# A change to a kernel

A Trainium2 kernel in Tile for eight cores. Each change is traced through the code before it is run; then its result is given, and at the end why.

## The inputs

From the reference program:

~~~python
kernel_name = 'mk_seq_preln_d1_jaxref_r2_cf2009'
~~~

The reference program's inputs, by name, type and shape, before any split over the cores:

~~~text
L0_attn_x: bfloat16 [2, 4096, 512]
L0_attn_Wk: bfloat16 [512, 512]
L0_attn_Wr: bfloat16 [512, 512]
L0_attn_Wo: bfloat16 [512, 512]
L0_attn_time_decay: bfloat16 [512]
L0_attn_time_first: bfloat16 [512]
L0_ffn_gamma1: bfloat16 [512]
L0_ffn_Wq: bfloat16 [512, 512]
L0_ffn_bq: bfloat16 [512]
L0_ffn_Wdown: bfloat16 [512, 64]
L0_ffn_bdown: bfloat16 [64]
L0_ffn_Wup: bfloat16 [64, 1024]
L0_ffn_bup: bfloat16 [1024]
L0_ffn_Wo: bfloat16 [512, 512]
L0_ffn_bo: bfloat16 [512]
L0_ffn_gamma2: bfloat16 [512]
L0_ffn_Wg: bfloat16 [512, 8]
L0_ffn_bg: bfloat16 [8]
L0_ffn_We: bfloat16 [8, 512, 512]
~~~

## The kernel

This version passes the check below. Parts that the changes do not touch are left out, as marked.

~~~python
import math
import numpy as np
import concourse.bass as bass
import concourse.tile as tile
from concourse import mybir
from concourse.masks import make_identity
from concourse.kernels.custom_comms.mesh import tile_mesh_allgather_device
BF = mybir.dt.bfloat16
F32 = mybir.dt.float32
A = mybir.AluOpType
AF = mybir.ActivationFunctionType
AX = mybir.AxisListType
P = 128
D = 512
KT = 4
N = 1024
NT = 8
CH = 512
NQ = N // CH
H = 16
HD = 32
E = 8
GROUP = [list(range(8))]
def input_shard_spec():
    return {"L0_attn_x": ("core_a", None, None)}
def kernel(tc, ins, outs):
    nc = tc.nc
    V, S, G, T = nc.vector, nc.scalar, nc.gpsimd, nc.tensor
# ... lines 29 to 52 left out
    def after(later, earlier):
        tc.add_manual_dep(later.ins, earlier.ins.name,
                          mybir.DependencyInfo(mybir.DependencyClass.NoSync, mybir.DependencyReason.DATA),
                          reason="activation table order")
    with tc.tile_pool(name="cst", bufs=1) as cst, \
            tc.tile_pool(name="wkv", bufs=2) as wkv, \
            tc.tile_pool(name="pmp", bufs=2, space=bass.MemoryType.PSUM) as pmp, \
            tc.tile_pool(name="mmp", bufs=4, space=bass.MemoryType.PSUM) as mmp, \
            tc.tile_pool(name="tpp", bufs=2, space=bass.MemoryType.PSUM) as tpp:
        def mm(name="mm"):
            return mmp.tile([P, 512], F32, name=name, tag="mm")
        def tp(name="tp"):
            return tpp.tile([P, 4, P], BF, name=name, tag="tp")
        xt = cst.tile([P, NT, D], BF, name="xt")
# ... lines 67 to 69 left out
        def load_x(q, j0, j1):
            nc.sync.dma_start(out=xt[:, 4 * q + j0:4 * q + j1, :],
                              in_=xv[q, bass.ds(c4, 1), :, j0:j1, :].rearrange("o p r d -> p (o r) d"))
        for j0, j1 in ((0, 1), (1, 2)):
            load_x(0, j0, j1)
        ident = cst.tile([P, P], BF, name="ident")
        make_identity(nc, ident[:])
        kball = cst.tile([P, KT, N], BF, name="kball")
        vball = cst.tile([P, KT, N], BF, name="vball")
        kb = [kball[:, m, :] for m in range(KT)]
        vb = [vball[:, m, :] for m in range(KT)]
        wt = cst.tile([P, KT, CH], F32, name="wt")
        npm = cst.tile([P, KT], F32, name="npm")
        th1 = [cst.tile([P, N], BF, name=f"th{m}") for m in range(KT)]
        WoT = cst.tile([P, KT, D], BF, name="WoT")
        Wq = cst.tile([P, KT, D], BF, name="Wq")
        Wdn = cst.tile([P, KT, 64], BF, name="Wdn")
        Wup = cst.tile([65, 2 * D], BF, name="Wup")
        Wo4 = cst.tile([P, H, D], BF, name="Wo4")
        We = cst.tile([P, E, KT, D], BF, name="We")
        Wg = cst.tile([P, KT, E], BF, name="Wg")
        vecs = cst.tile([P, 4, KT], BF, name="vecs")
        w = cst.tile([P, KT], F32, name="w")
        uw = cst.tile([P, KT], F32, name="uw")
        g1 = cst.tile([P, KT], F32, name="g1")
        bqz = cst.tile([P, D], BF, name="bqz")
        ones = cst.tile([P, P], BF, name="ones")
        g2 = cst.tile([P, KT], F32, name="g2")
        bdn = cst.tile([64, 1], BF, name="bdn")
        bo_bc = cst.tile([P, D], BF, name="bo_bc")
        bg_bc = cst.tile([P, E], BF, name="bg_bc")
        coefs = cst.tile([P, NQ, 3, 16], F32, name="coefs")
        kc = cst.tile([P, 8], F32, name="kc")
        one32 = cst.tile([P, 32], BF, name="one32")
        mAt = cst.tile([2, P], BF, name="mAt")
        mBt = cst.tile([2, 512], BF, name="mBt")
        pab = [cst.tile([P, 3, KT], F32, name=f"pab{q}") for q in range(NQ)]
        dw = cst.tile([P, NQ, 16, KT], F32, name="dw")
        sm = [cst.tile([P, 3, KT], F32, name=f"sm{q}") for q in range(NQ)]
        sm_all = [cst.tile([P, 8, 3 * KT], F32, name=f"sm_all{q}") for q in range(NQ)]
        latT = cst.tile([65, CH], BF, name="latT")
        with tc.tile_pool(name="sa", bufs=1) as sa, tc.tile_pool(name="sa2", bufs=2) as sa2:
            wk_raw = sa.tile([P, KT, D], BF, name="wk_raw")
            wr_raw = sa.tile([P, KT, D], BF, name="wr_raw")
            wo_raw = sa.tile([P, KT, D], BF, name="wo_raw")
# ... lines 115 to 126 left out
            G.memset(bqz[:], 0.0)
            nc.sync.dma_start(out=bqz[0:1, :], in_=ins["L0_ffn_bq"].rearrange("(o f) -> o f", o=1))
            nc.sync.dma_start(out=bdn[:], in_=ins["L0_ffn_bdown"].rearrange("(p o) -> p o", o=1))
            nc.sync.dma_start(out=bo_bc[:], in_=ins["L0_ffn_bo"].rearrange("(o f) -> o f", o=1).to_broadcast([P, D]))
# ... lines 131 to 133 left out
            for r in range(4):
                nc.sync.dma_start(out=Wo4[32 * r:32 * r + 32, :, :], in_=ins["L0_ffn_Wo"].rearrange("(h d) f -> d h f", d=HD))
            nc.sync.dma_start(out=Wg[:], in_=ins["L0_ffn_Wg"].rearrange("(k p) e -> p k e", p=P))
            G.memset(kc[:, 0:1], 1e-5)
            G.memset(kc[:, 2:3], 1e-6)
            G.memset(kc[:, 3:4], -0.5)
            G.memset(one32[:], 1.0)
            G.memset(ones[:], 1.0)
            G.memset(latT[64:65, :], 1.0)
            WkT = sa.tile([P, KT, D], BF, name="WkT")
            WrT = sa.tile([P, KT, D], BF, name="WrT")
            def wtrans(dst, raw, k, ev):
                t = mmp.tile([P, KT, P], BF, name="wtr", tag="mm")
                for m in range(KT):
                    T.transpose(t[:, m, :], raw[:, m, P * k:P * k + P], ident[:])
                (S.copy if ev is S else V.tensor_copy)(dst[:, k, :], t[:].rearrange("p a b -> p (a b)"))
            xnT = sa.tile([P, KT, N], BF, name="xnT")
            mv = sa.tile([P, NT, 2], F32, name="mv")
            rs = sa.tile([P, NT], F32, name="rs")
            ve = sa.tile([P, NT], F32, name="ve")
            xns = {}
            def ln_stat(i):
                st = sa2.tile([P, 6], F32, name="st")
                eg = V
                eg.bn_stats(st[:], xt[:, i, :])
                eg.bn_aggr(mv[:, i, :], st[:])
            def ln_rstd(i0):
                sl = slice(i0, i0 + 2)
                S.activation(ve[:, sl], mv[:, sl, 1], AF.Ln, bias=kc[:, 0:1])
                S.activation(rs[:, sl], ve[:, sl], AF.Exp, scale=-0.5)
            def ln_norm(i):
                xns[i] = sa.tile([P, D], BF, name=f"xn{i}") if i >= 4 else sa2.tile([P, D], BF, name="xn")
                (G if i >= 4 else V).tensor_scalar(xns[i][:], xt[:, i, :], mv[:, i, 0:1], rs[:, i:i + 1], A.subtract, A.mult)
            def ln_tr(i):
                t = tp()
                for k in range(KT):
                    T.transpose(t[:, k, :], xns[i][:, P * k:P * k + P], ident[:])
                (S.copy if i >= 4 else V.tensor_copy)(xnT[:, :, P * i:P * i + P], t[:])
            def kr_mm(q, m, wT):
                ps_ = mm("pk")
                for k in range(KT):
                    T.matmul(ps_[:], lhsT=wT[:, k, P * m:P * m + P], rhs=xnT[:, k, CH * q:CH * q + CH],
                             start=(k == 0), stop=(k == KT - 1))
                return ps_
            def gate(q, m):
                cs = slice(CH * q, CH * q + CH)
                tf = sa.tile([P, CH], F32, name=f"tf{m}") if q else sa2.tile([P, CH], F32, name="tf")
                S.activation(tf[:], vb[m][:, cs], AF.Exp, scale=-1.0)
                return tf
            def gate1(q, m, tf):
                G.tensor_scalar(th1[m][:, CH * q:CH * q + CH], tf[:], 1e7, 1.0, A.min, A.add)
            def summ(q, m, k_):
                s = wkv.tile([P, CH], F32, name="s", tag="al")
                first = V.tensor_tensor_reduce(s[:], wt[:, m, :], k_, 1.0, -3e38, A.add, A.max, accum_out=sm[q][:, 0, m:m + 1])
                V.tensor_scalar(npm[:, m:m + 1], sm[q][:, 0, m:m + 1], -1.0, None, A.mult)
                es = wkv.tile([P, CH], BF, name="es", tag="rc")
                S.activation(es[:], s[:], AF.Exp, bias=npm[:, m:m + 1], accum_out=sm[q][:, 2, m:m + 1])
                return s, es, first
            def summ_a(q, m, s, es):
                return V.scalar_tensor_tensor(s[:], es[:], 1.0, vb[m][:, CH * q:CH * q + CH], A.mult, A.mult,
                                       accum_out=sm[q][:, 1, m:m + 1])
            def exchange(q):
                tile_mesh_allgather_device(tc, sm_all[q][:], sm[q][:].rearrange("p a b -> p (a b)"),
                                           "R p f -> S p R f", replica_groups=GROUP, stream=f"sum{q}")
            qq = cst.tile([P, 16, KT], F32, name="qq")
            qa = cst.tile([P, 16, KT], F32, name="qa")
            def carry_p(q):
                nb = 8 * (q + 1)
                for j in range(q + 1):
                    V.tensor_tensor(qq[:, 8 * j:8 * j + 8], sm_all[j][:].rearrange("p r (a m) -> p r a m", a=3)[:, :, 0, :],
                                    dw[:, q, 8 * j:8 * j + 8], A.add)
                V.tensor_reduce(pab[q][:, 0, :], qq[:, 0:nb].rearrange("p r m -> p m r"), AX.X, A.max)
                V.tensor_tensor(qq[:, 0:nb], qq[:, 0:nb], pab[q][:, 0:1, :].to_broadcast([P, nb, KT]), A.subtract)
                S.activation(qq[:, 0:nb], qq[:, 0:nb], AF.Exp)
            def carry_ab(q):
                nb = 8 * (q + 1)
                V.tensor_tensor(qq[:, 0:nb], qq[:, 0:nb], coefs[:, q, 2, 0:nb].unsqueeze(2).to_broadcast([P, nb, KT]), A.mult)
                for a_ in (1, 2):
                    for j in range(q + 1):
                        V.tensor_tensor(qa[:, 8 * j:8 * j + 8], qq[:, 8 * j:8 * j + 8],
                                        sm_all[j][:].rearrange("p r (a m) -> p r a m", a=3)[:, :, a_, :], A.mult)
                    V.tensor_reduce(pab[q][:, a_, :], qa[:, 0:nb].rearrange("p r m -> p m r"), AX.X, A.add)
            st_ = [dict(x1=[], zb=[], h2T=[None] * 4, gbc=[None] * 4, xz=[None] * 4) for _ in range(NQ)]
            oTs = [cst.tile([P, KT, CH], BF, name="oT", tag="oT") for q in range(1)] * NQ
            def wkv_1(q, m, wk):
                pf = wkv.tile([P, CH + 1], F32, name="pf")
# ... lines 220 to 223 left out
                dl = wkv.tile([P, CH], BF, name="dl")
                V.scalar_tensor_tensor(dl[:], k_, w[:, m:m + 1], pf[:, 0:CH], A.subtract, A.subtract)
                yield 0.65
                X = wkv.tile([P, 3, CH], BF, name="X")
# ... lines 228 to 230 left out
                be = wkv.tile([P, 2, CH], BF, name="be")
                S.activation(be[:], X[:, 1:3, :], AF.Exp)
                al = wkv.tile([P, CH], F32, name="al")
                S.activation(al[:], X[:, 0, :], AF.Exp)
                wk[m] = [al, be]
                yield 0.7
            def wkv_2(q, m, wk):
                al, be = wk[m]
                v_ = vb[m][:, CH * q:CH * q + CH]
                af = wkv.tile([P, CH + 1], BF, name="af")
                bf = wkv.tile([P, CH + 1], BF, name="bf")
                bv = wkv.tile([P, CH], BF, name="bv")
                ev = wkv.tile([P, CH], BF, name="ev")
                (G if q else V).tensor_tensor(ev[:], be[:, 1, :], v_, A.mult)
                V.tensor_tensor(bv[:], be[:, 0, :], v_, A.mult)
                for j_, t_ in ((1, af), (2, bf)):
                    V.tensor_copy(t_[:, 0:1], pab[q][:, j_, m:m + 1])
                V.tensor_tensor_scan(bf[:, 1:], al[:], be[:, 0, :], pab[q][:, 2, m:m + 1], A.mult, A.add)
                dn = wkv.tile([P, CH], BF, name="dn")
                (V if (q, m) == (0, 3) else G).tensor_tensor(dn[:], be[:, 1, :], bf[:, 0:CH], A.add)
                (V if (q, m) == (0, 3) else G).tensor_tensor(dn[:], dn[:], th1[m][:, CH * q:CH * q + CH], A.mult)
                yield 1.7
                V.tensor_tensor_scan(af[:, 1:], al[:], bv[:], pab[q][:, 1, m:m + 1], A.mult, A.add)
                yield 1.2
                V.tensor_tensor(ev[:], ev[:], af[:, 0:CH], A.add)
                if (q, m) == (0, 3):
                    al = wkv.tile([P, CH], F32, name="al")
                S.activation(al[:], dn[:], AF.Ln)
                rc = wkv.tile([P, CH], BF, name="rc")
# ... lines 260 to 262 left out
            def wkv_3(q, m, wk):
                ev, rc = wk[m]
                V.tensor_tensor(oTs[q][:, m, :], ev[:], rc[:], A.mult)
                yield 0.5
            def wkv_all(q):
                wk = {}
                for st, m in ((1, 0), (1, 1), (2, 0), (1, 2), (2, 1), (3, 0), (1, 3), (2, 2), (3, 1), (2, 3), (3, 2), (3, 3)):
                    yield from {1: wkv_1, 2: wkv_2, 3: wkv_3}[st](q, m, wk)
            def run(g):
                for _ in g:
                    pass
            def gfold(k):
                G.tensor_scalar(Wg[:, k, :], Wg[:, k, :], g2[:, k:k + 1], None, A.mult)
                for eh in range(2):
                    G.tensor_scalar(We[:, 4 * eh:4 * eh + 4, k, :], We[:, 4 * eh:4 * eh + 4, k, :], g2[:, k:k + 1], None, A.mult)
            iota_i = sa.tile([P, CH], mybir.dt.int32, name="iota_i")
            iota_f = sa.tile([P, CH], F32, name="iota_f")
            ET = mybir.EngineType
            with tc.manual_schedule(engines={ET.PE, ET.Activation, ET.DVE, ET.Pool}):
# ... lines 282 to 317 left out
                ln_norm(5)
                fill = [lambda: (ln_stat(6), ln_stat(7), ln_rstd(6)), lambda: (ln_norm(6), ln_norm(7)),
                        lambda: None, lambda: None]
                prev = None
                for m in range(KT):
                    pk = kr_mm(0, m, WkT)
                    pr = kr_mm(0, m, WrT)
                    s, es, _ = summ(0, m, pk[:])
                    S.copy(vb[m][:, 0:CH], pr[:])
                    S.copy(kb[m][:, 0:CH], pk[:])
                    if prev:
                        summ_a(0, *prev)
                    fill[m]()
                    prev = (m, s, es)
                sa_last = summ_a(0, *prev)
                for q in range(NQ):
                    V.tensor_tensor(dw[:, q], coefs[:, q, 0, :].unsqueeze(2).to_broadcast([P, 16, KT]),
                                    w[:].unsqueeze(1).to_broadcast([P, 16, KT]), A.mult)
                    V.tensor_tensor(dw[:, q], dw[:, q], coefs[:, q, 1, :].unsqueeze(2).to_broadcast([P, 16, KT]), A.add)
                exchange(0)
                for e in range(E):
                    wd = nc.sync.dma_start(out=We[:, e], in_=ins["L0_ffn_We"][e].rearrange("(k p) f -> p k f", p=P))
                    tc.add_manual_dep(wd.ins, sa_last.ins.name,
                                      mybir.DependencyInfo(mybir.DependencyClass.Sync, mybir.DependencyReason.DATA),
                                      reason="expert weights load behind the carry exchange")
                def kr1(m):
                    pk = kr_mm(1, m, WkT)
                    pr = kr_mm(1, m, WrT)
                    S.copy(kb[m][:, CH:2 * CH], pk[:])
                    S.copy(vb[m][:, CH:2 * CH], pr[:])
                for i in range(4, 8):
                    ln_tr(i)
                carry_p(0)
                kr1(0)
                gate1(0, 0, gate(0, 0))
                gate1(0, 1, gate(0, 1))
                def fold(k):
                    S.activation(Wq[:, k, :], Wq[:, k, :], AF.Identity, scale=g1[:, k:k + 1])
                    S.activation(Wdn[:, k, :], Wdn[:, k, :], AF.Identity, scale=g1[:, k:k + 1])
                s1 = {}
                run(wkv_1(0, 0, s1))
                carry_ab(0)
                kr1(1)
                run(wkv_1(0, 1, s1))
# ... lines 362 to 384 left out
                run(wkv_3(0, 3, s1))
                for m in range(KT):
                    gate1(1, m, tf1[m])
                for k in range(KT - 1):
                    gfold(k)
                G.tensor_scalar(Wg[:, 3, :], Wg[:, 3, :], g2[:, 3:4], None, A.mult)
        with tc.tile_pool(name="c1", bufs=1, reuse_waits="tile") as c1, tc.tile_pool(name="c2", bufs=2, reuse_waits="tile") as c2, \
                tc.tile_pool(name="c4", bufs=4, reuse_waits="tile") as c4, tc.tile_pool(name="c6", bufs=6, reuse_waits="tile") as c6:
            def front_a(q, hk):
                hT = c1.tile([P, KT, CH], BF, name="hT", tag="hTet")
                x1s, zbs = st_[q]['x1'], st_[q]['zb']
                st_[q]['hT'] = hT
                pos = [mm("po") for r in range(4)]
                lis, mvs = {}, {}
                for m in range(KT):
                    if m == KT - 1:
                        hk("am")
                    for r in range(4):
                        T.matmul(pos[r][:], lhsT=oTs[q][:, m, P * r:P * r + P], rhs=WoT[:, m, :], start=(m == 0),
                                 stop=(m == KT - 1), skip_group_check=True)
                        if m == 0:
                            T.matmul(pos[r][:], lhsT=ident[:], rhs=xt[:, 4 * q + r, :], start=False, stop=False,
                                     skip_group_check=True)
                def stat(r):
                    po = pos[r]
                    x1 = c1.tile([P, D], BF, name=f"x1_{r}")
                    S.copy(x1[:], po[:])
                    st = c2.tile([P, 6], F32, name="st2")
                    V.bn_stats(st[:], po[:])
                    mv2 = c1.tile([P, 2], F32, name=f"mv2_{r}")
                    V.bn_aggr(mv2[:], st[:])
                    li = c1.tile([P, 2], F32, name=f"li_{r}")
                    V.tensor_scalar(li[:, 0:1], mv2[:, 1:2], 1e-5, None, A.add)
                    V.tensor_scalar(li[:, 1:2], mv2[:, 1:2], 1.0 + 1e-6, 1e-11, A.mult, A.add)
                    x1s.append(x1)
                    lis[r], mvs[r] = li, mv2
                def rstd(r):
                    S.activation(lis[r][:], lis[r][:], AF.Ln)
                    S.activation(lis[r][:], lis[r][:], AF.Exp, scale=-0.5)
                def norm(r):
                    hh = c2.tile([P, D], BF, name="hh")
                    V.tensor_scalar(hh[:], x1s[r][:], mvs[r][:, 0:1], lis[r][:, 1:2], A.subtract, A.mult)
                    t = tp()
                    for k in range(KT):
                        T.transpose(t[:, k, :], hh[:, P * k:P * k + P], ident[:])
                    ts_[r] = t
                def out(r):
                    S.copy(hT[:, :, P * r:P * r + P], ts_[r][:])
                ts_ = {}
                hk("a0")
                stat(0)
                stat(1)
                stat(2)
                rstd(0)
                norm(0)
                hk("n0")
                stat(3)
                rstd(1)
                norm(1)
                hk("n1")
                rstd(2)
                out(0)
                norm(2)
                hk("n2")
                rstd(3)
                out(1)
                norm(3)
                hk("n3")
                out(2)
                out(3)
                st_[q]["nrm"] = (mvs, lis)
            def front_z(q):
                x1s, zbs = st_[q]['x1'], st_[q]['zb']
                mvs, lis = st_[q]["nrm"]
                for r in range(4):
                    zb = c1.tile([P, D], BF, name=f"zb_{r}")
                    V.tensor_scalar(zb[:], x1s[r][:], mvs[r][:, 0:1], lis[r][:, 0:1], A.subtract, A.mult)
                    (V if q else G).tensor_tensor(zb[:], zb[:], bo_bc[:], A.add)
                    zbs.append(zb)
            def front_b(q, hk):
                hT = st_[q]["hT"]
                pl = mm("pl")
                for k in range(KT):
                    T.matmul(pl[0:64, :], lhsT=Wdn[:, k, :], rhs=hT[:, k, :], start=(k == 0), stop=(k == KT - 1))
                S.activation(latT[0:64, :], pl[0:64, :], AF.Identity, bias=bdn[:])
                q4 = c1.tile([P, P, H], BF, name="q4", tag="q4o4")
                k4 = c1.tile([P, P, H], BF, name="k4")
                v4 = c1.tile([P, P, H], BF, name="v4", tag="v4ex")
                vt = c1.tile([P, P * H], BF, name="vt")
                def q_mm(hg):
                    pq = mm("pq") if q else pmp.tile([P, D], F32, name="pq", tag="pm")
                    for hh_ in range(4):
                        h = 4 * hg + hh_
                        for k in range(KT):
                            for r in range(4):
                                T.matmul(pq[32 * r:32 * r + 32, P * hh_:P * hh_ + P],
                                         lhsT=Wq[:, k, HD * h:HD * h + HD], rhs=hT[:, k, P * r:P * r + P],
                                         start=(k == 0), stop=False, tile_position=(0, 32 * r), skip_group_check=True)
                        for r in range(4):
                            T.matmul(pq[32 * r:32 * r + 32, P * hh_:P * hh_ + P], lhsT=bqz[:, HD * h:HD * h + HD], rhs=ones[:],
                                     start=False, stop=True, tile_position=(0, 32 * r), skip_group_check=True)
                    return pq
                def evac(dst, hg, ps_, eng=S.copy):
                    eng(dst[:].rearrange("p t h -> p h t")[:, 4 * hg:4 * hg + 4, :], ps_[:].rearrange("p (h t) -> p h t", h=4))
                hk("bl")
                pq0 = q_mm(0)
                hk("bq")
                evac(q4, 0, pq0)
                hk("be")
                for hg in range(4):
                    pv = mm("pv4")
                    for hh_ in range(4):
                        h = 4 * hg + hh_
                        for c in range(4):
                            T.matmul(pv[32 * c:32 * c + 32, P * hh_:P * hh_ + P],
                                     lhsT=Wup[:, 64 * h + 32:64 * h + 64],
                                     rhs=latT[:].rearrange("p (r c n) -> p c r n", r=4, c=4)[:, c],
                                     start=True, stop=True, tile_position=(0, 32 * c), skip_group_check=True)
                    evac(v4, hg, pv)
                    hk(f"b{hg}")
                for hg in range(4):
                    if hg:
                        evac(q4, hg, q_mm(hg))
                    pk = mm("pk4")
                    for hh_ in range(4):
                        h = 4 * hg + hh_
                        for r in range(4):
                            T.matmul(pk[32 * r:32 * r + 32, P * hh_:P * hh_ + P],
                                     lhsT=Wup[:, 64 * h:64 * h + 32], rhs=latT[:, P * r:P * r + P],
                                     start=True, stop=True, tile_position=(0, 32 * r), skip_group_check=True)
                    evac(k4, hg, pk, V.tensor_copy)
                    hk(f"k{hg}")
                    if hg < 2:
                        for i_ in (2 * hg, 2 * hg + 1):
                            V.transpose(vt[:, 512 * i_:512 * i_ + 512], v4[:, 32 * i_:32 * i_ + 32, :].rearrange("p t h -> p (t h)"))
                st_[q].update(q4=q4, k4=k4, vt=vt)
            def front_c(q, hk):
                q4, k4 = st_[q]["q4"], st_[q]["k4"]
                et = c1.tile([P, 4, 512], BF, name="et", tag="hTet")
                ex = c1.tile([P, 4, 512], BF, name="ex", tag="v4ex")
                pss, mxs = {}, {}
                def sc(r):
                    ps = pss[r] = mm("ps")
                    T.matmul(ps[:], lhsT=mAt[:], rhs=mBt[:], start=True, stop=False, skip_group_check=True)
                    for b in range(16):
                        for c in range(4):
                            t0 = 32 * c + 2 * b
                            T.matmul(ps[32 * c:32 * c + 32, 32 * b:32 * b + 32],
                                     lhsT=q4[32 * r:32 * r + 32, t0:t0 + 2, :], rhs=k4[32 * r:32 * r + 32, t0:t0 + 2, :],
                                     start=False, stop=True, tile_position=(32 * r, 32 * c), skip_group_check=True)
                    mx = c2.tile([P, 16], BF, name="mx")
                    V.tensor_reduce(mx[:], ps[:].rearrange("p (b f) -> p b f", f=32), AX.X, A.max, negate=True)
                    mxs[r] = mx
                def sub(r):
                    T.matmul(pss[r][:], lhsT=ident[:], rhs=mxs[r][:].unsqueeze(2).to_broadcast([P, 16, 32]),
                             start=False, stop=True, skip_group_check=True)
                    S.activation(ex[:, r, :], pss[r][:], AF.Exp, scale=1.0 / math.sqrt(HD))
                def tr(r):
                    V.transpose(et[:, r, :], ex[:, r, :])
                sc(0)
                sc(1)
                sub(0)
                hk("c0")
                sc(2)
                sub(1)
                tr(0)
                hk("c1")
                sc(3)
                sub(2)
                tr(1)
                hk("c2")
                sub(3)
                tr(2)
                tr(3)
                hk("c3")
                st_[q]["et"] = et
            def front_d(q, hk):
                vt, et = st_[q]["vt"], st_[q]["et"]
                o4 = c1.tile([P, H, P], BF, name="o4", tag="q4o4")
                pns, pas = {}, {}
                def av(c):
                    pn, pa = pns[c], pas[c] = mm("pn"), mm("pa")
                    for r in range(4):
                        T.matmul(pn[32 * r:32 * r + 32, :], lhsT=one32[32 * c:32 * c + 32, :], rhs=et[32 * c:32 * c + 32, r, :],
                                 start=True, stop=True, tile_position=(32 * c, 32 * r), skip_group_check=True)
                    for b in range(16):
                        for r in range(4):
                            T.matmul(pa[32 * r:32 * r + 32, 32 * b:32 * b + 32],
                                     lhsT=vt[32 * c:32 * c + 32, 512 * r + 32 * b:512 * r + 32 * b + 32],
                                     rhs=et[32 * c:32 * c + 32, r, 32 * b:32 * b + 32],
                                     start=True, stop=True, tile_position=(32 * c, 32 * r), skip_group_check=True)
                    S.activation(pn[:], pn[:], AF.Ln)
                    rn = c2.tile([P, 512], BF, name="rn")
                    S.activation(rn[:], pn[:], AF.Exp, scale=-1.0)
                    V.tensor_tensor(o4[:].rearrange("p h t -> p t h")[:, 32 * c:32 * c + 32, :],
                                    pa[:].rearrange("p (t h) -> p t h", h=H), rn[:].rearrange("p (t h) -> p t h", h=H), A.mult)
                for c in range(4):
                    av(c)
                    hk(f"d{c}")
                pws = [mm(f"pw{r}") for r in range(4)]
                for h in range(H):
                    for r in range(4):
                        T.matmul(pws[r][:], lhsT=o4[32 * r:32 * r + 32, h, :], rhs=Wo4[32 * r:32 * r + 32, h, :],
                                 start=(h == 0), stop=(h == H - 1), tile_position=(32 * r, 0))
                st_[q]["pws"] = pws
            et_ = {}
            def e0(q, r):
                pws, zbs, x1s = st_[q]["pws"], st_[q]["zb"], st_[q]["x1"]
                z2 = c4.tile([P, D], BF, name="z2")
                V.tensor_tensor(z2[:], pws[r][:], zbs[r][:], A.add)
                ss = c4.tile([P, 1], F32, name="ss")
                S.activation(pws[r][:], z2[:], AF.Square, accum_out=ss[:])
                xz = c6.tile([P, D], BF, name="xz")
                G.tensor_tensor(xz[:], z2[:], x1s[r][:], A.add)
                st_[q]["xz"][r] = xz
                et_[q, r] = [z2, ss]
            def e1(q, r):
                z2, ss = et_[q, r]
                t = tp()
                for k in range(KT):
                    T.transpose(t[:, k, :], z2[:, P * k:P * k + P], ident[:])
                h2T = c4.tile([P, KT, P], BF, name="h2T")
                S.copy(h2T[:], t[:])
                S.activation(ss[:], ss[:], AF.Ln, scale=1.0 / D, bias=kc[:, 2:3])
                S.activation(ss[:], ss[:], AF.Exp, scale=-0.5)
                st_[q]["h2T"][r] = h2T
            def e2(q, r):
                h2T = st_[q]["h2T"][r]
                pg = tpp.tile([P, E], F32, name="pg", tag="tp")
                for k in range(KT):
                    T.matmul(pg[:], lhsT=h2T[:, k, :], rhs=Wg[:, k, :], start=(k == 0), stop=(k == KT - 1))
                et_[q, r].append(pg)
            def e3(q, r):
                _, ss, pg = et_[q, r]
                gl = c2.tile([P, E], F32, name="gl")
                V.scalar_tensor_tensor(gl[:], pg[:], ss[:], bg_bc[:], A.mult, A.add)
                gm = c2.tile([P, 2], F32, name="gm")
                V.tensor_reduce(gm[:, 0:1], gl[:], AX.X, A.max, negate=True)
                S.activation(gl[:], gl[:], AF.Exp, bias=gm[:, 0:1], accum_out=gm[:, 1:2])
                et_[q, r] = [ss, gl, gm]
            def e4(q, r):
                ss, gl, gm = et_[q, r]
                V.reciprocal(gm[:, 1:2], gm[:, 1:2])
                gb = c2.tile([P, E], BF, name="gb")
                V.tensor_scalar(gb[:], gl[:], gm[:, 1:2], ss[:], A.mult, A.mult)
                gbc = c4.tile([P, E, P], BF, name="gbc")
                for eh in range(2):
                    pb = mm("pb")
                    for e4 in range(4):
                        e = 4 * eh + e4
                        T.matmul(pb[:, P * e4:P * e4 + P], lhsT=gb[:, e:e + 1].to_broadcast([P, P]), rhs=ident[:],
                                 start=True, stop=True, skip_group_check=True)
                    S.copy(gbc[:, 4 * eh:4 * eh + 4, :].rearrange("p e t -> p (e t)"), pb[:])
                st_[q]["gbc"][r] = gbc
            ghs = {}
            def gate_h(q, r, eh):
                if (q, r, eh) in ghs:
                    return
                h2T, gbc = st_[q]["h2T"][r], st_[q]["gbc"][r]
                gh = c4.tile([P, 2, KT, P], BF, name="gh")
                for e2 in range(2):
                    e = 2 * eh + e2
                    (G if e >= 6 and (q, r) in ((0, 0), (0, 1), (0, 2)) else V).tensor_tensor(gh[:, e2], h2T[:], gbc[:, e:e + 1, :].to_broadcast([P, KT, P]), A.mult)
                ghs[q, r, eh] = gh
            def gather(q, r, ot):
                ag = (kball, vball)[r % 2][:].rearrange("p m (a d) -> p (m a) d", d=D)
                tile_mesh_allgather_device(tc, ag, ot[:], "R p f -> S p R f", replica_groups=GROUP)
                ov = out_d.rearrange("b (q c r p) d -> q r b p c d", q=NQ, c=4, p=P)[q, r]
                for b_ in range(2):
                    nc.sync.dma_start(out=ov[b_], in_=ag[:, 4 * b_:4 * b_ + 4, :])
            hold, held = [True], []
            cuts = {(1, 2): (0, 256, 512), (1, 3): (0, 256, 512)}
            def gather_part(q, r, ot, f):
                c0, c1_ = cuts[q, r][f:f + 2]
                ag = (kball, vball)[r % 2][:].rearrange("p m t -> p (m t)")[:, 8 * c0:8 * c1_].rearrange("p (a d) -> p a d", d=c1_ - c0)
                tile_mesh_allgather_device(tc, ag, ot, "R p f -> S p R f", replica_groups=GROUP, stream=f"half{f}")
                ov = out_d.rearrange("b (q c r p) d -> q r b p c d", q=NQ, c=4, p=P)[q, r]
                for b_ in range(2):
                    (nc.sync, nc.scalar)[b_].dma_start(out=ov[b_][:, :, c0:c1_], in_=ag[:, 4 * b_:4 * b_ + 4, :])
            def moe_part(q, r):
                ot = c2.tile([P, D], BF, name="ot")
                for f in range(2):
                    pm = pmp.tile([P, D], F32, name="pm", tag="pm")
                    c0, c1_ = cuts[q, r][f:f + 2]
                    for eh in range(4):
                        gate_h(q, r, eh)
                        for e2 in range(2):
                            e = 2 * eh + e2
                            for k in range(KT):
                                T.matmul(pm[:, 0:c1_ - c0], lhsT=ghs[q, r, eh][:, e2, k, :], rhs=We[:, e, k, c0:c1_],
                                         start=(e == 0 and k == 0), stop=(e == E - 1 and k == KT - 1))
                    V.tensor_tensor(ot[:, c0:c1_], pm[:, 0:c1_ - c0], st_[q]["xz"][r][:, c0:c1_], A.add)
                    gather_part(q, r, ot[:, c0:c1_], f)
                    if f == 0 and r == 2:
                        for eh in range(4):
                            gate_h(1, 3, eh)
            def moe_seq(tiles):
                pairs = [(q, r, eh) for q, r in tiles for eh in range(4)]
                def prefetch(i):
                    if i < len(pairs) and st_[pairs[i][0]]["gbc"][pairs[i][1]] is not None:
                        gate_h(*pairs[i])
                late = []
                def flush():
                    while late:
                        q, r, pm = late.pop()
                        ot = c2.tile([P, D], BF, name="ot")
                        V.tensor_tensor(ot[:], pm[:], st_[q]["xz"][r][:], A.add)
                        if hold[0]:
                            held.append((q, r, ot))
                        else:
                            gather(q, r, ot)
                for i, (q, r) in enumerate(tiles):
# ... lines 697 to 702 left out
                    pm = pmp.tile([P, D], F32, name="pm", tag="pm")
                    for eh in range(4):
                        for j in range(3):
                            prefetch(4 * i + eh + j)
                        for e2 in range(2):
                            e = 2 * eh + e2
                            for k in range(KT):
                                T.matmul(pm[:], lhsT=ghs[q, r, eh][:, e2, k, :], rhs=We[:, e, k, :],
                                         start=(e == 0 and k == 0), stop=(e == E - 1 and k == KT - 1))
                            if e == 2:
                                flush()
                            if e == E - 1:
                                late.append((q, r, pm))
                            yield
            def sum1(m):
                s, es, _ = summ(1, m, kb[m][:, CH:2 * CH])
                return m, s, es
            p_ = []
            def step(m):
                p_.append(sum1(m))
                if m:
                    summ_a(1, *p_[m - 1])
            W1 = wkv_all(1)
            def F(us):
                while us > 0:
                    c_ = next(W1, None)
                    if c_ is None:
                        return False
                    us -= c_
                return True
            def sfold(i):
                S.activation(We[:, 2 * i:2 * i + 2, 3, :], We[:, 2 * i:2 * i + 2, 3, :], AF.Identity, scale=g2[:, 3:4])
            def none():
                pass
            seq = moe_seq([(q, r) for q in range(NQ) for r in range(4)])
            cnt = [0]
            def M(n=1):
                for _ in range(n):
                    t_ = cnt[0] // 8
                    if t_ < 8 and st_[t_ // 4]["gbc"][t_ % 4] is not None:
                        next(seq, None)
                        cnt[0] += 1
            def hooks(d):
                return lambda k: d.get(k, none)()
            def tail(q, r):
                pass
            with tc.manual_schedule(engines={ET.PE, ET.Activation, ET.DVE, ET.Pool}):
                front_a(0, hooks({}))
                step(0)
                front_b(0, hooks({"bl": lambda: step(1), "bq": lambda: step(2), "be": lambda: step(3),
                                  "b0": lambda: (summ_a(1, *p_[3]), exchange(1)),
                                  **{f"k{i}": (lambda i=i: sfold(i)) for i in range(4)}}))
                front_c(0, hooks({
                                  "c0": lambda: carry_p(1), "c1": lambda: carry_ab(1), "c3": lambda: front_z(0)}))
                front_d(0, hooks({"d0": lambda: F(0.6), "d1": lambda: F(0.6), "d3": lambda: F(4.0)}))
                e0(0, 0)
                e1(0, 0)
                e0(0, 1)
                e1(0, 1)
                e2(0, 0)
                e0(0, 2)
                e2(0, 1)
                e3(0, 0)
# ... lines 766 to 784 left out
                F(1)
                e4(0, 3)
                while F(1.5):
                    M(1)
                hold[0] = False
                for h_ in held:
                    gather(*h_)
                print("chunks before front1", cnt)
                front_a(1, hooks({"a0": lambda: M(3), "n0": M, "n2": M}))
                front_b(1, hooks({"k0": M, "k1": M, "k2": M}))
                M(1)
                front_c(1, hooks({"c0": M, "c1": M, "c3": lambda: M(2)}))
                front_d(1, hooks({"d1": M, "d3": lambda: (M(1), front_z(1))}))
                M(3)
                e0(1, 0)
                e1(1, 0)
                e0(1, 1)
                M(1)
                e1(1, 1)
# ... lines 804 to 829 left out
~~~

## The check

Each version is built for the chip and then run in the instruction-level simulator with its race detector on. The run must end, and the outputs must be finite and agree with the reference within bounds. A version can fail by a data race, a semaphore race, a deadlock, NaN or inf, wrong values, a read of memory that it has not written, or a refusal by the build. The simulator fills memory that was never written with NaN and refuses most reads of bytes that still belong to an earlier tile. Tile gives a tile its slot at its first write; tiles of one tag take their slots in the order in which the code first writes them, while other ready work may be reordered; a deadlock over slots is found when the kernel is built. The race detector takes semaphore waits and drains, with what follows from them, as order. Queue order serves between TensorE's matmuls and transposes, except in the row-tile case below; on another engine it does not order a compute instruction's write after an earlier compute instruction's read, whatever the distance. It also counts as data races, when nothing orders them, two engines on one PSUM bank and 32-partition quadrant, reads included; two matmuls from different row tiles of one tiling mode into one bank and quadrant; and two Pool instructions in which different Q7 cores both read or both write the same 16 partitions, the cores being counted from each operand's start partition. A wait on an engine's compute instruction covers its earlier compute instructions. Most reads of SBUF or PSUM bytes last written under another tensor's name are refused, padding included.

## Change 1, to the kernel above

~~~diff
--- before.py
+++ after.py
@@ -434,14 +434,14 @@
                 hk("a0")
                 stat(0)
                 stat(1)
-                stat(2)
                 rstd(0)
                 norm(0)
                 hk("n0")
-                stat(3)
+                stat(2)
                 rstd(1)
                 norm(1)
                 hk("n1")
+                stat(3)
                 rstd(2)
                 out(0)
                 norm(2)
@@ -467,30 +467,29 @@
                 for k in range(KT):
                     T.matmul(pl[0:64, :], lhsT=Wdn[:, k, :], rhs=hT[:, k, :], start=(k == 0), stop=(k == KT - 1))
                 S.activation(latT[0:64, :], pl[0:64, :], AF.Identity, bias=bdn[:])
-                q4 = c1.tile([P, P, H], BF, name="q4", tag="q4o4")
-                k4 = c1.tile([P, P, H], BF, name="k4")
-                v4 = c1.tile([P, P, H], BF, name="v4", tag="v4ex")
+                q4 = c1.tile([P, 4, H, 32], BF, name="q4", tag="q4o4")
+                k4 = c1.tile([P, 4, H, 32], BF, name="k4")
+                v4 = c1.tile([P, P, H], BF, name="v4")
                 vt = c1.tile([P, P * H], BF, name="vt")
-                def q_mm(hg):
-                    pq = mm("pq") if q else pmp.tile([P, D], F32, name="pq", tag="pm")
-                    for hh_ in range(4):
-                        h = 4 * hg + hh_
-                        for k in range(KT):
-                            for r in range(4):
-                                T.matmul(pq[32 * r:32 * r + 32, P * hh_:P * hh_ + P],
-                                         lhsT=Wq[:, k, HD * h:HD * h + HD], rhs=hT[:, k, P * r:P * r + P],
-                                         start=(k == 0), stop=False, tile_position=(0, 32 * r), skip_group_check=True)
-                        for r in range(4):
-                            T.matmul(pq[32 * r:32 * r + 32, P * hh_:P * hh_ + P], lhsT=bqz[:, HD * h:HD * h + HD], rhs=ones[:],
-                                     start=False, stop=True, tile_position=(0, 32 * r), skip_group_check=True)
-                    return pq
-                def evac(dst, hg, ps_, eng=S.copy):
-                    eng(dst[:].rearrange("p t h -> p h t")[:, 4 * hg:4 * hg + 4, :], ps_[:].rearrange("p (h t) -> p h t", h=4))
+                def turn(dst, c, ps_):
+                    s_ = c2.tile([P, D], BF, name="qks")
+                    S.copy(s_[:], ps_[:])
+                    V.transpose(dst[:, c].rearrange("p h n -> p (h n)"), s_[:])
                 hk("bl")
-                pq0 = q_mm(0)
-                hk("bq")
-                evac(q4, 0, pq0)
-                hk("be")
+                for c in range(4):
+                    pq = mm("pq")
+                    for k in range(KT):
+                        T.matmul(pq[:], lhsT=hT[:, k, :].rearrange("p (r c n) -> p c r n", r=4, c=4)[:, c], rhs=Wq[:, k, :],
+                                 start=(k == 0), stop=False)
+                    T.matmul(pq[:], lhsT=ones[0:1, :], rhs=bqz[0:1, :], start=False, stop=True)
+                    turn(q4, c, pq)
+                    hk(f"q{c}")
+                for c in range(4):
+                    pk = mm("pk4")
+                    T.matmul(pk[:], lhsT=latT[:].rearrange("p (r c n) -> p c r n", r=4, c=4)[:, c],
+                             rhs=Wup[:].rearrange("p (h x) -> p h x", x=64)[:, :, 0:32], start=True, stop=True)
+                    turn(k4, c, pk)
+                    hk(f"k{c}")
                 for hg in range(4):
                     pv = mm("pv4")
                     for hh_ in range(4):
@@ -500,37 +499,22 @@
                                      lhsT=Wup[:, 64 * h + 32:64 * h + 64],
                                      rhs=latT[:].rearrange("p (r c n) -> p c r n", r=4, c=4)[:, c],
                                      start=True, stop=True, tile_position=(0, 32 * c), skip_group_check=True)
-                    evac(v4, hg, pv)
-                    hk(f"b{hg}")
-                for hg in range(4):
-                    if hg:
-                        evac(q4, hg, q_mm(hg))
-                    pk = mm("pk4")
-                    for hh_ in range(4):
-                        h = 4 * hg + hh_
-                        for r in range(4):
-                            T.matmul(pk[32 * r:32 * r + 32, P * hh_:P * hh_ + P],
-                                     lhsT=Wup[:, 64 * h:64 * h + 32], rhs=latT[:, P * r:P * r + P],
-                                     start=True, stop=True, tile_position=(0, 32 * r), skip_group_check=True)
-                    evac(k4, hg, pk, V.tensor_copy)
-                    hk(f"k{hg}")
-                    if hg < 2:
-                        for i_ in (2 * hg, 2 * hg + 1):
-                            V.transpose(vt[:, 512 * i_:512 * i_ + 512], v4[:, 32 * i_:32 * i_ + 32, :].rearrange("p t h -> p (t h)"))
-                st_[q].update(q4=q4, k4=k4, vt=vt)
+                    S.copy(v4[:].rearrange("p t h -> p h t")[:, 4 * hg:4 * hg + 4, :], pv[:].rearrange("p (h t) -> p h t", h=4))
+                    hk(f"v{hg}")
+                st_[q].update(q4=q4, k4=k4, v4=v4, vt=vt)
             def front_c(q, hk):
-                q4, k4 = st_[q]["q4"], st_[q]["k4"]
+                q4, k4, v4, vt = (st_[q][n] for n in ("q4", "k4", "v4", "vt"))
                 et = c1.tile([P, 4, 512], BF, name="et", tag="hTet")
-                ex = c1.tile([P, 4, 512], BF, name="ex", tag="v4ex")
+                ex = c1.tile([P, 4, 512], BF, name="ex")
                 pss, mxs = {}, {}
                 def sc(r):
                     ps = pss[r] = mm("ps")
                     T.matmul(ps[:], lhsT=mAt[:], rhs=mBt[:], start=True, stop=False, skip_group_check=True)
                     for b in range(16):
                         for c in range(4):
-                            t0 = 32 * c + 2 * b
                             T.matmul(ps[32 * c:32 * c + 32, 32 * b:32 * b + 32],
-                                     lhsT=q4[32 * r:32 * r + 32, t0:t0 + 2, :], rhs=k4[32 * r:32 * r + 32, t0:t0 + 2, :],
+                                     lhsT=q4[32 * r:32 * r + 32, c, :, 2 * b:2 * b + 2].rearrange("p h n -> p n h"),
+                                     rhs=k4[32 * r:32 * r + 32, c, :, 2 * b:2 * b + 2].rearrange("p h n -> p n h"),
                                      start=False, stop=True, tile_position=(32 * r, 32 * c), skip_group_check=True)
                     mx = c2.tile([P, 16], BF, name="mx")
                     V.tensor_reduce(mx[:], ps[:].rearrange("p (b f) -> p b f", f=32), AX.X, A.max, negate=True)
@@ -539,12 +523,18 @@
                     T.matmul(pss[r][:], lhsT=ident[:], rhs=mxs[r][:].unsqueeze(2).to_broadcast([P, 16, 32]),
                              start=False, stop=True, skip_group_check=True)
                     S.activation(ex[:, r, :], pss[r][:], AF.Exp, scale=1.0 / math.sqrt(HD))
+                def vtr(i_):
+                    V.transpose(vt[:, 512 * i_:512 * i_ + 512], v4[:, 32 * i_:32 * i_ + 32, :].rearrange("p t h -> p (t h)"))
                 def tr(r):
                     V.transpose(et[:, r, :], ex[:, r, :])
                 sc(0)
+                vtr(0)
+                vtr(1)
                 sc(1)
                 sub(0)
                 hk("c0")
+                vtr(2)
+                vtr(3)
                 sc(2)
                 sub(1)
                 tr(0)
@@ -749,11 +739,10 @@
             with tc.manual_schedule(engines={ET.PE, ET.Activation, ET.DVE, ET.Pool}):
                 front_a(0, hooks({}))
                 step(0)
-                front_b(0, hooks({"bl": lambda: step(1), "bq": lambda: step(2), "be": lambda: step(3),
-                                  "b0": lambda: (summ_a(1, *p_[3]), exchange(1)),
-                                  **{f"k{i}": (lambda i=i: sfold(i)) for i in range(4)}}))
-                front_c(0, hooks({
-                                  "c0": lambda: carry_p(1), "c1": lambda: carry_ab(1), "c3": lambda: front_z(0)}))
+                step(1)
+                front_b(0, hooks({"q3": lambda: step(2), "k3": lambda: (step(3), summ_a(1, *p_[3]), exchange(1))}))
+                front_c(0, hooks({"c0": lambda: sfold(0), "c1": lambda: (sfold(1), carry_p(1)),
+                                  "c2": lambda: (sfold(2), carry_ab(1)), "c3": lambda: (sfold(3), front_z(0))}))
                 front_d(0, hooks({"d0": lambda: F(0.6), "d1": lambda: F(0.6), "d3": lambda: F(4.0)}))
                 e0(0, 0)
                 e1(0, 0)
@@ -791,7 +780,7 @@
                     gather(*h_)
                 print("chunks before front1", cnt)
                 front_a(1, hooks({"a0": lambda: M(3), "n0": M, "n2": M}))
-                front_b(1, hooks({"k0": M, "k1": M, "k2": M}))
+                front_b(1, hooks({"q3": M, "k3": lambda: M(2)}))
                 M(1)
                 front_c(1, hooks({"c0": M, "c1": M, "c3": lambda: M(2)}))
                 front_d(1, hooks({"d1": M, "d3": lambda: (M(1), front_z(1))}))
~~~

### Trace

1. The hunks, in order.
- front_a: `stat(2)` moves behind `hk("n0")` and `stat(3)` behind `hk("n1")`. It touches the "mm" slots of `pos`, and `st2`.
- front_b: `q4` and `k4` become [P, 4, H, 32]; `v4` loses the tag "v4ex"; `q_mm` and `evac` go. A helper `turn` uses a new c2 tile `qks`. The q and k matmuls become token-major, and `pq` is always an "mm" tile.
- front_b tail: the v evacuation is inlined, the vt transposes leave, and `v4` goes into `st_`.
- front_c: `ex` gets its own tag, `sc` indexes the new layout, and `vtr` is added.
- Schedule: `step`, `exchange(1)`, `sfold` and `carry_*` move for q=0, and the M hooks move for q=1.

2. front_a order. `rstd(1)` needs `lis[1]`, written by `stat(1)` before "a0" ends. `rstd(2)` follows `stat(2)`, and `rstd(3)` follows `stat(3)`. `x1s.append` still runs in the order 0, 1, 2, 3. Does the later release of pos[2] and pos[3] starve anyone? All four "mm" slots are held by `pos`. The hooks here are empty for q=0 and are M for q=1, whose accumulator comes from `pmp`. The next `mm` is `pl`, after all four stats. This closes.

3. q arithmetic. For c=0, the lhsT holds tokens t = 128r + n, n in 0..31, so output partition is 32r+n and column is 32h+d. `S.copy` brings this into `s_`, and the 32x32 block transpose puts s_[32r+n, 32h+d] at q4[32r+d, c, h, n]. The old q4[32r+d, 32c+n, h] held the same value. In `sc`, b=0 reads n=0,1, b=7 reads 14,15 and b=15 reads 30,31, turned to (n h), which matches t0 = 32c+2b. The transpose keeps blocks in place, as `V.transpose(et[:, r, :], ex[:, r, :])` needs too.

4. Bias. `lhsT=ones[0:1, :], rhs=bqz[0:1, :]` is K=1 and adds row 0 of bqz to all 128 partitions. That row is loaded by DMA after the memset, and `ones` is memset. The order of f is 32h+d, as in the old `bqz[:, HD * h:HD * h + HD]`. The group starts at k=0 and stops at the bias, and N=512 fits one 2 KiB bank.

5. k arithmetic. K is 65 for both `latT` and `Wup`, with row 64 of latT set to 1. The rhs view is [65, 16, 32], 512 columns, from `Wup` columns 64h..64h+31, the old slice. This closes on shapes and values.

6. PSUM slots in front_b. Each `pq` or `pk4` is one "mm" slot, read once by `S.copy` in `turn`. With four slots, the fifth tile waits for the first copy, which waits for its matmuls and a `qks` slot. The third `qks` waits for the first `V.transpose`, already issued ahead. Hook work at q3 is `step(2)`: its `s` slot (tag "al", two slots) needs `summ_a` of chunk 0, issued in `step(1)`. No cycle.

7. front_c. `ex` is first written in `sub(0)` and `v4` is still read by `vtr(2)` afterwards, so sharing one slot would have made a wait behind a later read; separate tags avoid it. `et` (tag "hTet") is first written by `tr(0)`, after the last read of hT in front_b. `vt` is complete after `vtr(3)`, before front_d reads it. `o4` takes the slot of `q4` after `sc(3)`. The order closes.

8. Moved calls. `exchange(1)` at k3 follows `summ_a(1, *p_[3])`; `carry_p(1)` at c1 and `carry_ab(1)` at c2 follow it. `F` in front_d starts later. The four `sfold` calls end at c3, ahead of M in the printed order. For q=1, M runs once at q3 and twice at k3, three chunks as before. The omitted lines of moe_seq and wkv are not needed for that.

9. SBUF space. Does the untagging fit? The cst tiles per partition:
- xt, kball, vball, wt, and the four th1 together: 5 × 8192 = 40960.
- WoT and Wq 8192, Wdn 512, Wup 2048, Wo4 16384, We 32768: running total 100864.
- Wg, vecs, npm, w, uw, g1, g2, bdn, bg_bc, kc and one32: about 416; running 101280.
- bqz, bo_bc 2048; ident, ones 512; coefs 384; mAt, mBt 1280: 105504.
- pab, dw, sm, sm_all: 128 + 512 + 128 + 768 = 1536; latT 1024; qq, qa 512; oT 4096: 112672.

10. wkv, two slots each: al 2048, rc 1024, pf 1056, dl 1024, X 3072, be 2048, af and bf 2112, bv, ev and dn 3072. The sum is 15456, doubled 30912. The running total is 143584. These pools are the outer `with`, so they live beside c1..c6.

11. The c pools before the change. c1: hTet, q4o4, k4, v4ex and vt are 5 × 4096, the x1_ and zb_ tiles are 8 × 1024, and mv2_ and li_ are 256, giving 28928. c2: st2, mx, gl, gm and gb are 160 and hh, rn and ot are 3072, doubled 6464. c4: z2, ss, h2T, gbc and gh are 1024 + 32 + 1024 + 2048 + 2048 = 6176, times four 24704. c6: 6144. Together 66240, in all 209824.

12. The Trainium skill's page on SBUF gives 224 KiB active less 16 KiB of DMA-descriptor scratch, about 208 KiB usable, which is 212992 bytes. The old total leaves about 3168 bytes. The change adds 4096 for the split of "v4ex" into `v4` and `ex`, and 2 × 1024 for `qks`: 6144. `q4` and `k4` keep 4096 each. The new total is 215968, about 2976 bytes over. Does anything shrink? No tag of SBUF is removed; the freed `pq` use of `pmp` is PSUM. Padding to 32 bytes accounts for far less than 2976. The left-out lines could only add tiles. `sa` and `sa2` are closed before c1 opens and give nothing more.

13. Weighing. Values, slot order and hooks hold in every place traced. The one fault is the space total, which no schedule alters and which is met when the pools are placed at build, before any run. Its margin of about 3 KB rests on the usable size being the stated 208 KiB. The forecast is a refusal by the build for lack of SBUF space.

Verdict before the run: the build refuses it (chance of passing: 22 in 100).

### Result

The version was refused by the build.

~~~text
AssertionError: matmul: the stationary operand (lhsT) lowers to [[2048, 128], [128, 4], [1, 32]], which must be a [K, M] pattern with exactly one free dimension (got 3 dims including the partition dim); slice or rearrange lhsT so its free dims merge (the compiler back end: "RHS AP can only have one free dimension")
~~~

## Trying a fix

The message reads the stationary operand as 2048 elements per partition row, 128 rows, then [128, 4] and [1, 32]. `hT` has KT * CH = 2048 elements per row. Its view `"p (r c n) -> p c r n"` at one `c` takes four runs of 32 tokens, 128 apart, so its free dims cannot merge. The q matmul of the change set this off. The same slip stands in the `latT` view of the k matmul, and in `sc`, where the `q4` view has steps [1, 2], [32, 16]. A repair must supply single-step columns. Storing `hT`, and so `latT`, in order (c r n) does it at the source. `q4` must be token-major, with a copy after its block transpose; `k4` is moving and may stay. Step 10 also counts float32 `pf` as 1056 instead of 2080 bytes, so the SBUF excess of step 12 is likely larger, and the added tiles must share old slots.

~~~diff
--- before.py
+++ after.py
@@ -430,5 +430,6 @@
                     ts_[r] = t
                 def out(r):
-                    S.copy(hT[:, :, P * r:P * r + P], ts_[r][:])
+                    S.copy(hT[:].rearrange("p k (c r n) -> p k r c n", c=4, r=4)[:, :, r],
+                           ts_[r][:].rearrange("p k (c n) -> p k c n", c=4))
                 ts_ = {}
                 hk("a0")
@@ -468,26 +469,28 @@
                     T.matmul(pl[0:64, :], lhsT=Wdn[:, k, :], rhs=hT[:, k, :], start=(k == 0), stop=(k == KT - 1))
                 S.activation(latT[0:64, :], pl[0:64, :], AF.Identity, bias=bdn[:])
-                q4 = c1.tile([P, 4, H, 32], BF, name="q4", tag="q4o4")
+                q4 = c1.tile([P, 4, 32, H], BF, name="q4", tag="q4o4")
                 k4 = c1.tile([P, 4, H, 32], BF, name="k4")
-                v4 = c1.tile([P, P, H], BF, name="v4")
+                v4 = c1.tile([P, P, H], BF, name="v4", tag="v4ex")
                 vt = c1.tile([P, P * H], BF, name="vt")
-                def turn(dst, c, ps_):
-                    s_ = c2.tile([P, D], BF, name="qks")
+                def turn(dst, ps_):
+                    s_ = c2.tile([P, D], BF, name="qks", tag="hh")
                     S.copy(s_[:], ps_[:])
-                    V.transpose(dst[:, c].rearrange("p h n -> p (h n)"), s_[:])
+                    V.transpose(dst, s_[:])
                 hk("bl")
                 for c in range(4):
                     pq = mm("pq")
                     for k in range(KT):
-                        T.matmul(pq[:], lhsT=hT[:, k, :].rearrange("p (r c n) -> p c r n", r=4, c=4)[:, c], rhs=Wq[:, k, :],
+                        T.matmul(pq[:], lhsT=hT[:, k, P * c:P * c + P], rhs=Wq[:, k, :],
                                  start=(k == 0), stop=False)
                     T.matmul(pq[:], lhsT=ones[0:1, :], rhs=bqz[0:1, :], start=False, stop=True)
-                    turn(q4, c, pq)
+                    qt = c2.tile([P, D], BF, name="qt", tag="rn")
+                    turn(qt[:], pq)
+                    V.tensor_copy(q4[:, c], qt[:].rearrange("p (h n) -> p n h", h=H))
                     hk(f"q{c}")
                 for c in range(4):
                     pk = mm("pk4")
-                    T.matmul(pk[:], lhsT=latT[:].rearrange("p (r c n) -> p c r n", r=4, c=4)[:, c],
+                    T.matmul(pk[:], lhsT=latT[:, P * c:P * c + P],
                              rhs=Wup[:].rearrange("p (h x) -> p h x", x=64)[:, :, 0:32], start=True, stop=True)
-                    turn(k4, c, pk)
+                    turn(k4[:, c].rearrange("p h n -> p (h n)"), pk)
                     hk(f"k{c}")
                 for hg in range(4):
@@ -498,5 +501,5 @@
                             T.matmul(pv[32 * c:32 * c + 32, P * hh_:P * hh_ + P],
                                      lhsT=Wup[:, 64 * h + 32:64 * h + 64],
-                                     rhs=latT[:].rearrange("p (r c n) -> p c r n", r=4, c=4)[:, c],
+                                     rhs=latT[:, P * c:P * c + P],
                                      start=True, stop=True, tile_position=(0, 32 * c), skip_group_check=True)
                     S.copy(v4[:].rearrange("p t h -> p h t")[:, 4 * hg:4 * hg + 4, :], pv[:].rearrange("p (h t) -> p h t", h=4))
@@ -506,5 +509,4 @@
                 q4, k4, v4, vt = (st_[q][n] for n in ("q4", "k4", "v4", "vt"))
                 et = c1.tile([P, 4, 512], BF, name="et", tag="hTet")
-                ex = c1.tile([P, 4, 512], BF, name="ex")
                 pss, mxs = {}, {}
                 def sc(r):
@@ -514,5 +516,5 @@
                         for c in range(4):
                             T.matmul(ps[32 * c:32 * c + 32, 32 * b:32 * b + 32],
-                                     lhsT=q4[32 * r:32 * r + 32, c, :, 2 * b:2 * b + 2].rearrange("p h n -> p n h"),
+                                     lhsT=q4[32 * r:32 * r + 32, c, 2 * b:2 * b + 2, :],
                                      rhs=k4[32 * r:32 * r + 32, c, :, 2 * b:2 * b + 2].rearrange("p h n -> p n h"),
                                      start=False, stop=True, tile_position=(32 * r, 32 * c), skip_group_check=True)
@@ -532,8 +534,9 @@
                 vtr(1)
                 sc(1)
+                vtr(2)
+                vtr(3)
+                ex = c1.tile([P, 4, 512], BF, name="ex", tag="v4ex")
                 sub(0)
                 hk("c0")
-                vtr(2)
-                vtr(3)
                 sc(2)
                 sub(1)
~~~

Each changed stationary view now has one free dim, 128 or 32 elements at step 1, and the moving views address the same tokens. `qks` uses the slots of `hh`, `qt` those of `rn`, whose tag defaults to its name, and `ex` again follows `v4` after `vtr(3)`, so the SBUF total returns to that of the kernel. Remaining risks are the three-dim copy into `hT`, the bias matmul with K = 1, and the new hook order around the left-out lines. Passing is more likely than not. Chance of passing: 70 in 100.

The patched version passed the check.

The run confirms that the one-free-dim stationary views, the scattered `hT` copy and the slot sharing pass together; the patched version was not run on a chip. It cures the fault. The try's "must" is too strong for the "copy after its block transpose". The patch gives up the own slot of `ex` and moves `vtr(2)` and `vtr(3)` ahead of `sub(0)`. The SBUF excess was never tested.

## Why change 1 failed

The rule comes from the message: outside `perf_mode=DoubleRow`, a stationary operand lowers to the partition dimension and exactly one free dimension; a moving operand may keep several, as the `latT` view did as `rhs` in the passing kernel. Before the change the `latT` view stood only as `rhs`, `hT` entered `lhsT` nowhere, and the `q4` slice `t0:t0 + 2, :` was 32 contiguous elements. The first q matmul, at c=0 and k=0, already breaks the rule.

On a chip. The build refuses this version, so no program exists and nothing reaches a chip.

The trace in hindsight. The outcome was forecast rightly from a wrong cause: step 12's SBUF total decided it.

Step 5, "This closes on shapes and values", is false on shape: the `latT` lhsT has two free dimensions where one is allowed. Step 13, "The one fault is the space total", is false: three lhsT operands are illegal.

Step 2 is false where it puts `stat(1)` before "a0" ends: `hk("a0")` is called before `stat(0)`. Its conclusion stands, since `stat(1)` still precedes `rstd(1)`.

Step 3 is right on values, but left the form of its two lhsT views, of `hT` and of `q4`, untested.

Step 10 is false on `pf`, as the try says, and two slots add 2048 bytes. The totals of steps 11 and 12 become 211872 before and 218016 after, with about 1,000 bytes left and then about 5,000 over, so the margin of about 3 KB in step 13 is wrong too. These totals rest on left-out lines adding no tile. Whether the space would also be refused was not run: the patched version lacks that growth, since `ex` is back in the slot of `v4` and `qks` uses the slots of `hh`, which takes back all 6144 bytes.

To carry over. When a change moves a rearranged view into `lhsT`, write out its [step, count] pairs and check that the free dimensions merge into one, even if the same view was accepted as `rhs`.
